# Attention loop on the tensor engine: splitting the value-weighting matmuls by query columns and reordering them around the scores

A Trainium2 kernel in raw Bass, reviewed for correctness before it was run.

## The reference

~~~python
import numpy as np
import jax
import jax.numpy as jnp
def _softmax(x, axis=-1):
    return jax.nn.softmax(x, axis=axis)
def _gelu(x):
    return jax.nn.gelu(x, approximate=True)
def _silu(x):
    return jax.nn.silu(x)
def _sigmoid(x):
    return jax.nn.sigmoid(x)
def _layernorm(x, axis=-1, eps=1e-05):
    m = jnp.mean(x, axis=axis, keepdims=True)
    v = jnp.var(x, axis=axis, keepdims=True)
    return (x - m) / jnp.sqrt(v + eps)
def _scatter_add(tgt, idx, src, axis=0):
    return tgt.at[idx].add(src)
def _segment_sum(src, seg, n):
    return jax.ops.segment_sum(src, seg, n)
kernel_name = 'mk_macaron_d1_jaxref_r4_e17090'
def setup_inputs(seed: int=0):
    np.random.seed(seed)
    _w = jnp.asarray
    def _L0_attn_setup():
        import jax, jax.numpy as jnp
        import numpy as np
        H = 16
        def _alibi_slopes(n):
            start = 2.0 ** (-2.0 ** (-(np.log2(n) - 3)))
            return np.array([start * start ** i for i in range(n)], dtype=np.float32)
        key = jax.random.key(seed)
        ks = jax.random.split(key, 6)
        B, L, C = (2, 512, 256)
        scale = 0.02
        return {'q': jax.random.normal(ks[0], (B, L, C), dtype=jnp.float32), 'Wq': jax.random.normal(ks[1], (C, C), dtype=jnp.float32) * scale, 'Wk': jax.random.normal(ks[2], (C, C), dtype=jnp.float32) * scale, 'Wv': jax.random.normal(ks[3], (C, C), dtype=jnp.float32) * scale, 'Wo': jax.random.normal(ks[4], (C, C), dtype=jnp.float32) * scale, 'bo': jax.random.normal(ks[5], (C,), dtype=jnp.float32) * scale}
    _L0_attn_in = _L0_attn_setup()
    def _L0_ffn_setup():
        import jax, jax.numpy as jnp
        import numpy as np
        DIM = 256
        HIDDEN = 768
        SCALE = 1.0 / 127.0
        def _dequant(w_int, dtype):
            return w_int.astype(dtype) * jnp.asarray(SCALE, dtype)
        key = jax.random.key(seed)
        k_x, k_g, k_u, k_d = jax.random.split(key, 4)
        x = jax.random.normal(k_x, (4, 512, DIM), dtype=jnp.float32)
        w_gate = jax.random.randint(k_g, (HIDDEN, DIM), -127, 128, dtype=jnp.int32)
        w_up = jax.random.randint(k_u, (HIDDEN, DIM), -127, 128, dtype=jnp.int32)
        w_down = jax.random.randint(k_d, (DIM, HIDDEN), -127, 128, dtype=jnp.int32)
        return {'x': x, 'w_gate': w_gate, 'w_up': w_up, 'w_down': w_down}
    _L0_ffn_in = _L0_ffn_setup()
    _d = {'L0_attn_q': _L0_attn_in['q'], 'L0_attn_Wq': _L0_attn_in['Wq'], 'L0_attn_Wk': _L0_attn_in['Wk'], 'L0_attn_Wv': _L0_attn_in['Wv'], 'L0_attn_Wo': _L0_attn_in['Wo'], 'L0_attn_bo': _L0_attn_in['bo'], 'L0_ffn_w_gate': _L0_ffn_in['w_gate'], 'L0_ffn_w_up': _L0_ffn_in['w_up'], 'L0_ffn_w_down': _L0_ffn_in['w_down']}
    _x0 = _d['L0_attn_q']
    _d['L0_attn_q'] = jax.random.normal(jax.random.fold_in(jax.random.key(seed), 1), (8, 512, 256), dtype=_x0.dtype)
    del _x0
    return _d
def reference(L0_attn_q, L0_attn_Wq, L0_attn_Wk, L0_attn_Wv, L0_attn_Wo, L0_attn_bo, L0_ffn_w_gate, L0_ffn_w_up, L0_ffn_w_down):
    def _L0_attn_ref(q, Wq, Wk, Wv, Wo, bo):
        import jax, jax.numpy as jnp
        import numpy as np
        H = 16
        def _alibi_slopes(n):
            start = 2.0 ** (-2.0 ** (-(np.log2(n) - 3)))
            return np.array([start * start ** i for i in range(n)], dtype=np.float32)
        B, L, C = q.shape
        D = C // H
        inv_sqrt_d = jnp.asarray(D, q.dtype) ** (-0.5)
        def proj(x, W):
            return (x @ W.T).reshape(B, L, H, D).transpose(0, 2, 1, 3)
        qh, kh, vh = (proj(q, Wq), proj(q, Wk), proj(q, Wv))
        pos = jnp.arange(L)
        rel = jnp.abs(pos[None, :] - pos[:, None]).astype(q.dtype)
        slopes = jnp.asarray(_alibi_slopes(H), dtype=q.dtype)
        bias = (-slopes)[:, None, None] * rel
        scores = jnp.einsum('bhld,bhsd->bhls', qh, kh) * inv_sqrt_d + bias[None]
        attn = jax.nn.softmax(scores, axis=-1)
        out = jnp.einsum('bhls,bhsd->bhld', attn, vh)
        out = out.transpose(0, 2, 1, 3).reshape(B, L, C)
        return out @ Wo.T + bo
    def _L0_ffn_ref(x, w_gate, w_up, w_down):
        import jax, jax.numpy as jnp
        import numpy as np
        DIM = 256
        HIDDEN = 768
        SCALE = 1.0 / 127.0
        def _dequant(w_int, dtype):
            return w_int.astype(dtype) * jnp.asarray(SCALE, dtype)
        wg = _dequant(w_gate, x.dtype)
        wu = _dequant(w_up, x.dtype)
        wd = _dequant(w_down, x.dtype)
        gate = jnp.einsum('bsd,hd->bsh', x, wg)
        up = jnp.einsum('bsd,hd->bsh', x, wu)
        h = jax.nn.silu(gate) * up
        return jnp.einsum('bsh,dh->bsd', h, wd)
    x = L0_attn_q
    x = x + 0.5 * _L0_ffn_ref(_layernorm(x, axis=-1), L0_ffn_w_gate, L0_ffn_w_up, L0_ffn_w_down)
    x = x + _L0_attn_ref(_layernorm(x, axis=-1), L0_attn_Wq, L0_attn_Wk, L0_attn_Wv, L0_attn_Wo, L0_attn_bo)
    x = x + 0.5 * _L0_ffn_ref(_layernorm(x, axis=-1), L0_ffn_w_gate, L0_ffn_w_up, L0_ffn_w_down)
    return x
_drawn_inputs = setup_inputs
def setup_inputs(seed=0):
    import zlib
    import numpy as np
    out = dict(_drawn_inputs(seed))
    spreads = {}
    factors = {'L0_attn_Wq': 35.652,
     'L0_attn_Wk': 35.332,
     'L0_attn_Wv': 34.73,
     'L0_attn_Wo': 34.803,
     'L0_attn_bo': 64.0}
    for name, (base, spread) in spreads.items():
        noise = np.random.default_rng([zlib.crc32(name.encode()), seed]).standard_normal(out[name].shape)
        drawn = base * np.exp(spread * noise) if base else spread * noise
        out[name] = jnp.asarray(drawn.astype(out[name].dtype))
    for name, factor in factors.items():
        out[name] = (out[name] * factor).astype(out[name].dtype)
    return out
~~~

## The kernel before

This version passed the check below.

Parts that the change does not touch are left out, as marked.

~~~python
from contextlib import ExitStack
import numpy as np
import concourse.bass as bass
from concourse import mybir
F32 = mybir.dt.float32
F32R = mybir.dt.float32r
I32 = mybir.dt.int32
ALU = mybir.AluOpType
ACT = mybir.ActivationFunctionType
P = 128
B, L, C = 8, 512, 256
H, D = 16, 16
FF = 768
TT = L // P
KC = C // P
FT = FF // P
QH = 4
NQ = H // QH
STEPS = 2 * TT
NSEG = 6
HALVES = (0, 43, 85)
TERMS = 3
ROW_BIAS = TERMS * D
ROW_MAX = ROW_BIAS + 2 * NSEG
ROWS = ROW_MAX + 2
GROUP = 64
NP = H // 2
CHUNKS = 2
MOVES = 16 * 2 * TERMS
DEQ = float(np.float32(1.0 / 127.0))
EXACT = 4096.0
EPS = 1e-5
MAGIC = float(0x5F3759DF)
NEWTON = 3
LINKS = 3 + 3 * NEWTON
LN_OPS = TT + TT + LINKS
# ... lines 37 to 39 left out
def head_of(n, j, i):
    return QH * n + j + 2 * i
HEADS_IN_ORDER = [head_of(n, j, i) for n in range(NQ) for j in range(2) for i in range(2)]
SLOPE_UNITS = [float(slopes()[0]), 1.0]
def tables():
# ... lines 45 to 53 left out
    qb = np.zeros((2, 2 * NSEG, NP, L), np.float32)
    for n in range(NQ):
        for j in range(2):
            for i in range(2):
# ... lines 58 to 62 left out
    for e in range(2):
        at = e * P + np.arange(P)
        far = np.abs(at - centre[half[at] // 2])
        over = (half[at][None, :] == half[at][:, None]) & (far[None, :] > far[:, None])
        excess = np.where(over, 2.0 * np.abs(at[None, :] - at[:, None]), 0.0)
        by_head = -slopes().astype(np.float64)[HEADS_IN_ORDER]
        diag[:, e] = np.exp(by_head[None, :, None] * excess[:, None, :])
    scale = np.array([D ** -0.5 / np.float32(SLOPE_UNITS[p % 2]) for p in range(P)], np.float32).reshape(P, 1)
    return {"q_bias": qb, "k_bias": kb, "diag_table": diag, "eye_table": np.eye(P, dtype=np.float32), "q_scale": scale}
FILLS = {
    (0, 1): "xt0_next", (0, 3): "xt1_next", (0, 4): "max1", (0, 5): "heads3_prev", (0, 7): "qk0_next",
    (1, 1): "turn0_prev", (1, 3): "qk1_next", (1, 4): "max2", (1, 5): "heads0", (1, 7): "qk2_next",
    (2, 1): "turn1_prev", (2, 3): "v0_next", (2, 4): "max3", (2, 5): "heads1", (2, 7): "qk3_next",
    (3, 1): "v1_next", (3, 3): "out0_prev", (3, 4): "max0_next", (3, 5): "heads2", (3, 7): "out1_prev",
}
ALL_FILLS = list(FILLS.values())
BANKS_BEFORE = {"qk0_next": 4, "qk1_next": 5, "v0_next": 4, "v1_next": 5, "qk2_next": 4, "qk3_next": 5, "max0_next": 4}
FILLS_BEFORE = list(BANKS_BEFORE)
FIRST_ROWS_AT = {2: range(0, 2), 3: range(2, TT)}
FIRST_TURN_AT = (4, 1)
FIRST_AT = {(4, 4): "qk0_next", (4, 5): "qk1_next", (5, 0): "v0_next", (5, 1): "v1_next", (5, 2): "qk2_next", (5, 3): "qk3_next"}
FIRST_MAX_AT = {(B - 3, 5): range(0, 2), (B - 2, 0): range(2, 4), (B - 2, 2): range(4, 6), (B - 2, 4): range(6, 8),
                (B - 2, 5): range(8, 10), **{(B - 1, f): range(2 * f + 10, 2 * f + 12) for f in range(FT)}}
FIRST_MAX_DOWN = {2: range(22, 24), 4: range(24, 26)}
FIRST_V = 5
LAST_BLOCKS_AT = {(2, 3): 0, (2, 6): 1, (3, 1): 2, (3, 3): 3}
APPLY_AT = {(1, 2): 0, (1, 4): 1, (1, 6): 2, (2, 2): 3}
FIRST_ROWS_C_AT = {(1, 3): 0, (1, 6): 1, (2, 3): 2, (3, 1): 3}
PLACE_AT = {(3, 4): 0, (3, 5): 1, (3, 6): 2}
DIVIDE_LATER, SPLIT_LATER = 2, 2
FIRST_FILLS = [f for f in ALL_FILLS if not f.endswith("_prev")]
LAST_FILLS = [f for f in ALL_FILLS if not f.endswith("_next") or f.startswith("xt")]
TAIL_FILLS = ["heads3_prev", "turn0_prev", "turn1_prev", "out0_prev", "out1_prev"]
TAIL_AT = {(0, 1): "heads3_prev", (1, 1): "turn0_prev", (1, 4): "turn1_prev", (2, 1): "out0_prev", (2, 4): "out1_prev"}
IN_ORDER = ([(-1, f) for f in FILLS_BEFORE] + [(0, f) for f in FIRST_FILLS] +
            [(b, f) for b in range(1, B - 1) for f in ALL_FILLS] +
            [(B - 1, f) for f in LAST_FILLS] + [(B, f) for f in TAIL_FILLS])
MAX_TILES = 2 * NQ * STEPS
MAX_LEAD = 26
def max_tiles_at(b, step):
    made = MAX_LEAD + 2 * step
    return range(made, min(made + 2, MAX_TILES) if b == B - 1 else made + 2)
SPLIT_POOL, SPLIT_DVE, HEADS, OUT = ("qk", "turn"), ("xt",), ("heads",), ("out",)
SPLIT = SPLIT_POOL + SPLIT_DVE
STAGED = SPLIT + HEADS + OUT
def count_before(b, name, kinds):
    return len([f for _, f in IN_ORDER[:IN_ORDER.index((b, name))] if f.startswith(kinds)])
def fill_no(b, name):
    return count_before(b, name, ("",))
def slot_of(b, name):
    return count_before(b, name, STAGED) % 2
def two_before(b, name):
    staged = [(c, f) for c, f in IN_ORDER if f.startswith(STAGED)]
    i = staged.index((b, name))
    return staged[i - 2] if i >= 2 else None
def build_program(nc, d_x, d_wgu, d_wdn, d_watt, d_bo, d_qb, d_kb, d_diag, d_eye, d_scale, d_out):
    d_qrows = nc.dram_tensor("q_rows_scratch", (2, 2 * NSEG, NP, L), F32).ap()
    d_krows = nc.dram_tensor("k_rows_scratch", (ROWS - ROW_BIAS, L), F32).ap()
    with ExitStack() as ctx:
        def sem(name):
            return ctx.enter_context(nc.semaphore(name))
        cursor = [-(-nc.sbuf_base // 32) * 32]
        def sb(name, shape, dt=F32, at=None):
            size = 4 * int(np.prod(shape[1:]))
            offset = cursor[0] if at is None else at
            if at is None:
                cursor[0] += -(-size // 32) * 32
            assert offset + size <= nc.sbuf_usable_end
            return nc.alloc_sbuf_tensor_at(name, shape, dt, offset=offset)
        def here():
            return cursor[0]
        x_sb = sb("x_sb", [P, B * TT * C])
        wgu_r = sb("wgu_r", [P, KC, 2 * FF], F32R, at=here())
        wgu = sb("wgu", [P, KC, 2 * FF])
        wdn_r = sb("wdn_r", [P, FT, C], F32R, at=here())
        wdn = sb("wdn", [P, FT, C])
        wqkv = sb("wqkv", [P, 2, KC, 3 * C], F32R)
        wo = sb("wo", [P, 2, KC, C], F32R)
        bo = sb("bo", [P, C])
        eye = sb("eye", [P, P])
        diag = sb("diag", [P, 2, H, P])
        q_scale = sb("q_scale", [P, 1])
        q_aug = [sb(f"q_aug{side}", [P, NP, L], F32R) for side in range(2)]
        wgu_i = sb("wgu_i", [P, KC, 2 * FF], I32, at=here())
        wdn_i = sb("wdn_i", [P, FT, C], I32, at=here() + 4 * KC * 2 * FF)
        k_aug0 = sb("k_aug0", [P, NP, L], F32R)
        v_aug = sb("v_aug", [P, TT, H, 2 * D])
        xn = sb("xn", [P, TT, C])
        xnt = sb("xnt", [P, 2, KC, L], F32R)
        row_max = sb("row_max", [P, 2, 2, 2, TT])
        den = sb("den", [P, 2, TT, QH, 1])
        stats = sb("stats", [P, 2, TT, 6])
        mean_var = sb("mean_var", [P, 2, TT, 2])
# ... lines 156 to 169 left out
        cursor[0] = own
        probs = sb("probs", [P, 2, QH, L])
        k_aug = [k_aug0, sb("k_aug1", [P, NP, L], F32R)]
        v_new = sb("v_new", [P, TT, C])
        max_row = sb("max_row", [TT * QH, P])
        max_parts = sb("max_parts", [TT * QH, 2, P], F32R)
        cursor[0] = max(here(), ffn_end)
        parts = sb("parts", [P, 2, 2, L], F32R)
        heads_t = sb("heads_t", [P, L])
        heads = sb("heads", [P, TT, C])
        att_t = sb("att_t", [P, 2, KC, L], F32R)
        stage = sb("stage", [P, 2, L])
        ps = ctx.enter_context(nc.psum_tensor("ps", [P, 8, L], F32))
        scores_at, max_at, pv, misc = 0, 4, ps[:, 6, :], 7
        gate_at, up_at, turn_at, y_at = 0, 2, 4, 6
        def first(b):
# ... lines 186 to 188 left out
        def bank_of(b, name):
            return ps[:, BANKS_BEFORE[name] if b < 0 else misc, :]
        x_in = [sem(f"x_loaded{b}") for b in range(B)]
        gu_in = [sem(f"gu_in{k}") for k in range(KC)]
# ... lines 193 to 214 left out
        st_done, exp_done, fixed = sem("st_done"), sem("exp_done"), sem("fixed")
        pv_done, heads_t_ready, den_ready, v_ready = (sem(n) for n in ("pv_done", "heads_t_ready", "den_ready", "v_ready"))
        block = ctx.enter_context(nc.Block())
        def wait(eng, s, value):
# ... lines 219 to 225 left out
        def fills_of(b):
            return FIRST_FILLS if first(b) else LAST_FILLS if last(b) else ALL_FILLS
        def x_of(b, tile, n=1):
            at = b * (TT * C) + tile * C
            return x_sb[:, bass.ds(at, n * C)]
        def fill_parts(b, name):
            base = name.split("_")[0]
            seq = b + 1 if name.endswith("_next") else b - 1 if name.endswith("_prev") else b
            return seq, base[:-1], int(base[-1])
        def hi_and_lo(name):
            base = name.split("_")[0]
            kind, part = base[:-1], int(base[-1])
            if kind == "qk":
                return parts[:, part % 2, 0, :], parts[:, part % 2, 1, :]
            to = xnt if kind == "xt" else att_t
            return to[:, 0, part, :], to[:, 1, part, :]
        @block.sync
        def _(sp):
# ... lines 244 to 267 left out
            def move_rows(b, name):
# ... lines 269 to 272 left out
                for i in range(2):
                    for term, half in enumerate((0, 0, 1) if is_k else (0, 1, 0)):
                        at = i * GROUP + term * D
                        to = (k_aug if is_k else q_aug)[seq % 2][at:at + D, pairs, :].bitcast(F32)
                        sp.dma_start(to.rearrange("p q t -> p (q t)"),
                                     parts[i * GROUP:(i + 1) * GROUP, is_k, half, :].bitcast(F32)
                                     ).then_inc(rows_moved[is_k], 16)
            def move_max(b, name):
                seq, kind, part = fill_parts(b, name)
                sp.wait_ge(max_split, seq * NQ + part + 1)
                for o in range(2):
                    at = ROW_MAX + o
# ... lines 285 to 292 left out
            for b in range(B):
                move_max(b, "max1")
                if not last(b):
                    wait(sp, st_done, b * (NQ * STEPS))
                    move_rows(b, "qk0_next")
                move_max(b, "max2")
# ... lines 299 to 312 left out
        def _(pool):
            pool.wait_ge(w_seen, KC + 2)
            nc.gpsimd.partition_all_reduce(w_top[:, :], w_max[:, KC + 1:KC + 2], P, bass.bass_isa.ReduceOp.max).then_inc(w_reduced, 1)
            def lay_ones():
                pool.wait_ge(w_ready, KC + 1)
                nc.gpsimd.memset(v_aug[:], 1.0).then_inc(ones_set, 1)
                pool.wait_ge(ones_set, 1)
            def split_hidden(w, b):
# ... lines 321 to 333 left out
                if w == 0 and b == FIRST_V:
                    pool.wait_ge(drained, fill_no(-1, "v1_next") + 1)
                    for quad in range(3):
                        place_v(0, quad)
            def place_v(b, quad):
                nc.gpsimd.tensor_copy(
                    v_aug[:, :, quad * QH:(quad + 1) * QH, 0:D],
# ... lines 341 to 353 left out
            def split_max(b, name):
                seq, kind, part = fill_parts(b, name)
                quad_no = seq * NQ + part
                pool.wait_ge(drained, fill_no(b, name) + 1)
                wait(pool, max_moved, quad_no * (16 * 2))
                nc.gpsimd.tensor_copy(max_parts[:, 0, :], max_row[:, :]).then_inc(max_hi, 1)
                pool.wait_ge(max_hi, quad_no + 1)
                nc.gpsimd.tensor_tensor(max_parts[:, 1, :], max_row[:, :], max_parts[:, 0, :].bitcast(F32), ALU.subtract
                                        ).then_inc(max_split, 1)
# ... lines 363 to 369 left out
            pool.wait_ge(att_in, 16 * 2)
            def add_bo(b, tiles):
                if first(b):
                    pool.wait_ge(first_rows_ready, TT)
# ... lines 374 to 378 left out
            def apply_kept(b, tile):
# ... lines 380 to 382 left out
                nc.gpsimd.tensor_scalar(xn[:, tile, :], x_of(b, tile), kept_mean[:, at:at + 1],
                                        kept_rstd[:, at:at + 1], ALU.subtract, ALU.mult).then_inc(xn_ready, 1)
            def turn(b):
                for n in range(NQ):
                    for s in range(STEPS):
                        kt, pair = s // 2, s % 2
                        g = b * (NQ * STEPS) + n * STEPS + s
                        if (n, s) == (0, 3) and not first(b):
                            pool.wait_ge(pv_done, b * (NQ * TT))
                        if (n, s) in PLACE_AT and not last(b):
                            pool.wait_ge(pv_done, b * (NQ * TT) + (PLACE_AT[n, s] + 1) * TT)
                            pool.wait_ge(drained, fill_no(b, "v1_next") + 1)
                        name = FILLS.get((n, s))
# ... lines 396 to 416 left out
        def _(act):
# ... lines 418 to 455 left out
            def empty(b, name):
# ... lines 457 to 469 left out
                elif kind == "v":
                    if not (isinstance(seq, int) and seq == 0):
                        act.wait_ge(v_ready, NQ * seq)
                    nc.scalar.copy(v_new[:, 2 * part:2 * part + 2, :],
                                   bank.rearrange("p (t c) -> p t c", t=2)).then_inc(drained, 1)
                elif kind == "max":
                    quad_no = seq * NQ + part
                    wait(act, max_split, quad_no)
                    nc.scalar.copy(max_row[:, :], bank[0:TT * QH, 0:P]).then_inc(drained, 1)
            def round_hi(b, name):
                seq, kind, part = fill_parts(b, name)
# ... lines 481 to 493 left out
            drain(-1, "max0_next")
            def take_heads(quad_no):
                act.wait_ge(pv_done, (quad_no + 1) * TT)
                nc.scalar.copy(heads_t[:, :], pv).then_inc(heads_t_ready, 1)
            def turn(b):
                for n in range(NQ):
                    for s in range(STEPS):
# ... lines 501 to 508 left out
                        act.wait_ge(st_done, g + 1)
                        wait(act, pv_done, quad_no * TT + kt - 1)
                        at = scores_at + 2 * pair
                        nc.scalar.activation(probs[:, kt % 2, 2 * pair:2 * pair + 2, :], ps[:, at:at + 2, :],
# ... lines 513 to 523 left out
        def _(dve):
# ... lines 525 to 532 left out
            def ln_links(at, slots, which):
                these = slice(slots[0], slots[-1] + 1)
                v, y, t = var[:, these, :], rstd[:, these, :], newton[:, these, :]
                for link in which:
# ... lines 537 to 547 left out
                    else:
                        ins = nc.vector.scalar_tensor_tensor(y, t, 1.5, y, ALU.add, ALU.mult)
                    ins.then_inc(ln_step, 1)
            def ln_apply(at, b, tiles):
                for tile in tiles:
                    dve.wait_ge(ln_step, at + LINKS)
                    nc.vector.tensor_scalar(xn[:, tile, :], x_of(b, tile), mean_var[:, 0, tile, 0:1],
                                            rstd[:, 0, tile:tile + 1], ALU.subtract, ALU.mult).then_inc(xn_ready, 1)
            def keep(at, b, slot):
                for to, of in ((kept_mean, mean_var[:, slot, :, 0]), (kept_rstd, rstd[:, slot, :])):
                    dve.wait_ge(ln_step, at + LINKS)
                    nc.vector.tensor_scalar(to[:, bass.ds(b * TT, TT)], of, 1.0, None, ALU.mult).then_inc(kept, 1)
            def apply_kept(b, tiles):
                for tile in tiles:
                    dve.wait_ge(kept, 2 * (b + 1))
                    at = b * TT + tile
                    nc.vector.tensor_scalar(xn[:, tile, :], x_of(b, tile), kept_mean[:, bass.ds(at, 1)],
                                            kept_rstd[:, bass.ds(at, 1)], ALU.subtract, ALU.mult).then_inc(xn_ready, 1)
            def first_rows_kept(tiles):
                for tile in tiles:
                    dve.wait_ge(kept, 2)
# ... lines 569 to 648 left out
            def split_weights():
# ... lines 650 to 652 left out
                nc.vector.tensor_tensor(wo[:, 1, :, :], w_att[:, :, 3 * C:4 * C], wo[:, 0, :, :].bitcast(F32),
                                        ALU.subtract).then_inc(watt_ready, 1)
            def row_maxima(b, tiles):
                for tile in tiles:
                    quad, u = tile // (2 * STEPS), tile % (2 * STEPS)
# ... lines 658 to 667 left out
            def largest(column, weights):
                nc.vector.tensor_reduce(w_max[:, column:column + 1], weights, mybir.AxisListType.X, ALU.max,
                                        apply_absolute_value=True).then_inc(w_seen, 1)
            dve.wait_ge(gu_in[0], 16)
            largest(0, wgu_i[:, 0, :])
# ... lines 673 to 695 left out
            def split(b, name):
                hi, lo = hi_and_lo(name)
                dve.wait_ge(split_hi, count_before(b, name, SPLIT) + 1)
                nc.vector.tensor_tensor(lo, stage[:, slot_of(b, name), :], hi.bitcast(F32), ALU.subtract
                                        ).then_inc(done[SPLIT_DVE], 1)
            def divide(b, name):
                seq, kind, part = fill_parts(b, name)
                got = stage[:, slot_of(b, name), :].rearrange("p (t g d) -> p t g d", t=TT, g=QH)
                dve.wait_ge(drained, fill_no(b, name) + 1)
                nc.vector.reciprocal(den[:, part % 2, :, :, :], got[:, :, :, D:D + 1]).then_inc(den_ready, 1)
                dve.wait_ge(den_ready, seq * NQ + part + 1)
                nc.vector.tensor_tensor(
                    heads[:, :, part * QH * D:(part + 1) * QH * D].rearrange("p t (g d) -> p t g d", g=QH),
                    got[:, :, :, 0:D], den[:, part % 2, :, :, :].to_broadcast([P, TT, QH, D]), ALU.mult
                ).then_inc(done[HEADS], 1)
            def first_rows(step):
# ... lines 712 to 720 left out
                elif step == 2:
                    ln_links(at, (0,), range(4, LINKS))
                else:
                    ln_apply(at, 0, range(TT))
            def last_blocks(step):
# ... lines 726 to 733 left out
                elif step == 2:
                    ln_links(a_done + 2 * TT, (0, 1), range(2, 7))
                else:
                    ln_links(a_done + 2 * TT, (0, 1), range(7, LINKS))
                    keep(a_done + 2 * TT, B - 2, 1)
                    keep(a_done + 2 * TT, B - 1, 0)
            def turn(b):
                for n in range(NQ):
                    for s in range(STEPS):
                        tiles = max_tiles_at(b, n * STEPS + s)
                        row_maxima(b, tiles[:1])
                        name = FILLS.get((n, s - DIVIDE_LATER))
                        if name in fills_of(b) and name.startswith(HEADS):
                            divide(b, name)
                        name = FILLS.get((n, s - SPLIT_LATER))
                        if name in fills_of(b) and name.startswith(SPLIT_DVE):
                            split(b, name)
                        if first(b) and (n, s) in LAST_BLOCKS_AT:
                            last_blocks(LAST_BLOCKS_AT[n, s])
                        if b + 2 == B and (n, s) in FIRST_ROWS_C_AT:
                            first_rows(FIRST_ROWS_C_AT[n, s])
                        row_maxima(b, tiles[1:])
            turns(dve, turn)
            for tile in range(TT):
                ln_stats(0, 1, tile)
# ... lines 759 to 761 left out
        def _(pe):
            def matmul(out, lhs, rhs, start, stop, **k):
                return nc.tensor.matmul(out, lhs, rhs, start=start, stop=stop, **k)
            def turn_x(w, b):
                s = ffn[w]
                pe.wait_ge(xn_ready, TT * (2 * B + b if w == 1 else b + 1))
                if w == 1:
                    wait(pe, s["xnt_ready"], 2 * b - 2)
                else:
                    wait(pe, s["xnt_ready"], 2 * b)
                for k in range(KC):
                    for t in range(TT):
                        ins = nc.tensor.transpose(ps[:, turn_at + k, t * P:(t + 1) * P],
                                                  xn[:, t, k * P:(k + 1) * P], eye[:])
                    ins.then_inc(s["turned"], 1)
            def split_products(out, lhs, lhs_at, rhs, rhs_at, halves=range(KC)):
                for k in halves:
                    for a, c in ((0, 0), (0, 1), (1, 0)):
                        ins = matmul(out, lhs[:, a, k, lhs_at], rhs[:, c, k, rhs_at], (k, a, c) == (0, 0, 0),
                                     (k, a, c) == (KC - 1, 1, 0))
                return ins
            def fill(b, name, halves=(0, 1)):
                at = fill_no(b, name)
                seq, kind, part = fill_parts(b, name)
                tiles = [t for half in halves for t in (2 * half, 2 * half + 1)]
                bank = bank_of(b, name)
                bank_tiles = bank.rearrange("p (t c) -> p t c", t=2)
                if halves[0] == 0:
                    wait(pe, drained, at if b >= 0 or kind == "max" else at - 1)
                rows_of = xnt if b >= 0 else att_t
                if kind == "xt":
                    if halves[0] == 0:
                        pe.wait_ge(xn_ready, TT * (B + seq))
                    for t in tiles:
                        ins = nc.tensor.transpose(bank[:, t * P:(t + 1) * P], xn[:, t, part * P:(part + 1) * P], eye[:])
                elif kind == "qk":
                    if name == "qk0_next":
                        if b < 0:
                            pe.wait_ge(first_split, KC)
                            pe.wait_ge(watt_ready, 2)
                        else:
                            wait_done(pe, b, "xt1_next")
                    w0 = (part % 2) * C + (part // 2) * P
                    ins = split_products(bank, wqkv, slice(w0, w0 + P), rows_of, slice(0, L), halves)
                elif kind == "v":
                    for t in halves:
                        tok = (2 * part + t) * P
                        ins = split_products(bank_tiles[:, t, :], rows_of, slice(tok, tok + P), wqkv, slice(2 * C, 3 * C))
                elif kind == "max":
                    if halves[0] == 0:
                        pe.wait_ge(s1_used, (seq * NQ + part + 1) * (2 * STEPS))
                        if b < 0:
                            pe.wait_ge(s1_used, FIRST_MAX_DOWN[2][0])
                    if halves[0] == 0:
                        ins = nc.tensor.transpose(bank[0:TT * QH, 0:P], row_max[:, part % 2].rearrange("p i j t -> p (i j t)"), eye[:])
                elif kind == "heads":
                    if halves[0] == 0:
                        pe.wait_ge(heads_t_ready, seq * NQ + part + 1)
                    for t in tiles:
                        ins = nc.tensor.transpose(bank[:, t * P:(t + 1) * P], heads_t[:, t * P:(t + 1) * P], eye[:])
                elif kind == "turn":
                    if halves[0] == 0:
                        wait_done(pe, *((seq, "heads1") if part == 0 else (b, "heads3_prev")))
                    for t in tiles:
                        ins = nc.tensor.transpose(bank[:, t * P:(t + 1) * P], heads[:, t, part * P:(part + 1) * P], eye[:])
                elif kind == "out":
                    if name == "out0_prev":
                        wait_done(pe, b, "turn1_prev")
                    for t in halves:
                        tok = (2 * part + t) * P
                        ins = split_products(bank_tiles[:, t, :], att_t, slice(tok, tok + P), wo, slice(0, C))
                if halves[-1] == 1 and kind != "max":
                    ins.then_inc(filled, 1)
                if halves[0] == 0 and kind == "max":
                    ins.then_inc(filled, 1)
            def scores_for_max(b, tiles):
                for tile in tiles:
                    quad, u = (tile // (2 * STEPS)) % NQ, tile % (2 * STEPS)
                    seq = b + tile // MAX_TILES
                    pair, t, rows = 2 * quad + u // STEPS, (u % STEPS) // 2, (1 - u % 2) * GROUP
                    if u == 0 and quad == 0 and seq < 2:
                        pe.wait_ge(aug_in[seq], 16 * 4)
                    if u == 0 and quad % 2 == 0:
                        for moved in rows_moved:
                            pe.wait_ge(moved, (seq * CHUNKS + quad // 2 + 1) * MOVES)
                    if seq == 0 and tile < 2:
                        pe.wait_ge(drained, fill_no(-1, "qk3_next") + 1)
# ... lines 849 to 851 left out
                    matmul(max_bank(tile), q_aug[seq % 2][rows:rows + ROW_MAX, pair, t * P:(t + 1) * P],
                           k_aug[seq % 2][rows:rows + ROW_MAX, pair, :], True, True).then_inc(s1_done, 1)
            def ffn_turn(w, b):
                s = ffn[w]
                if w == 0:
                    pe.wait_ge(s["xnt_ready"], 2 * b + 2)
                else:
                    wait(pe, s["xnt_ready"], 2 * b)
                either(lambda weights, r: gate_up(weights[0], r, w, b))
# ... lines 861 to 870 left out
            def turn_first_rows():
                pe.wait_ge(first_rows_ready, TT)
                for k in range(KC):
                    for t in range(TT):
                        ins = nc.tensor.transpose(ps[:, turn_at + k, t * P:(t + 1) * P],
                                                  heads[:, t, k * P:(k + 1) * P], eye[:])
                    ins.then_inc(first_turned, 1)
            def gate_up(weights, dtype, w, b):
                s = ffn[w]
                for f in range(FT):
                    wait(pe, s["hid_ready"], FT * b + f - 1)
                    for which, at, done in ((0, gate_at, "gate_done"), (1, up_at, "up_done")):
                        w0 = which * FF + f * P
                        for k in range(KC):
                            for part in range(2):
                                moving = xnt[:, part, k, :]
                                ins = matmul(ps[:, at + f % 2, :], weights[:, k, w0:w0 + P],
                                             moving if dtype == F32R else moving.bitcast(F32),
                                             k == 0 and part == 0, k == KC - 1 and part == 1)
                        ins.then_inc(s[done], 1)
                    if w == 1 and (b, f) in TAIL_AT:
                        wait(pe, s["y_used"], 2 * b)
                        fill(B, TAIL_AT[b, f])
                    if w == 0 and (b, f) == FIRST_TURN_AT:
                        turn_first_rows()
                    if w == 0 and (b, f) in FIRST_AT:
                        fill(-1, FIRST_AT[b, f])
                    if w == 0 and (b, f) in FIRST_MAX_AT:
                        scores_for_max(0, FIRST_MAX_AT[b, f])
            def down(weights, dtype, w, b):
                s = ffn[w]
                for f in range(FT):
                    if f == 3 and not last(b):
                        if w == 0:
                            wait(pe, drained, len([at for at in FIRST_AT if at[0] <= b]))
                            wait(pe, s1_used, sum(len(tiles) for at, tiles in FIRST_MAX_AT.items() if at[0] <= b))
                        turn_x(w, b + 1)
                    if w == 0 and last(b):
                        if f == 0:
                            fill(-1, "max0_next")
                        if f in FIRST_MAX_DOWN:
                            scores_for_max(0, FIRST_MAX_DOWN[f])
                    for part in range(2):
                        pe.wait_ge(s["hid_lo" if part else "hid_hi"], FT * b + f + 1)
                        for t in range(TT):
                            out = ps[:, y_at + t // 2, (t % 2) * C:(t % 2 + 1) * C]
                            tokens = hid_r[:, part, f, t * P:(t + 1) * P]
                            ins = matmul(out, tokens if dtype == F32R else tokens.bitcast(F32), weights[:, f, :],
                                         f == 0 and part == 0 and t % 2 == 0, f == FT - 1 and part == 1,
                                         skip_group_check=True)
                            if f == FT - 1 and part == 1 and t % 2 == 1:
                                ins.then_inc(s["y_done"], 1)
            pe.wait_ge(eye_in, 16)
            turn_x(0, 0)
            pe.wait_ge(w_ready, KC + 1)
            pe.wait_ge(beyond_ready, 1)
            general = pe.value_load(beyond[0:1, 0:1], min_val=0, max_val=1)
            turns(pe, lambda b: ffn_turn(0, b))
            def weigh_values(quad_no, quad, kt, seq):
                pe.wait_ge(fixed, quad_no * STEPS + 2 * kt + 2)
                if kt == 0:
                    pe.wait_ge(v_ready, seq * NQ + quad + 1)
                    wait(pe, heads_t_ready, quad_no)
                for g in range(QH):
                    ins = matmul(pv[32 * g:32 * g + 32, :], v_aug[:, kt, quad * QH + g, :], probs[:, kt % 2, g, :],
                                 kt == 0, kt == TT - 1, skip_group_check=True)
                ins.then_inc(pv_done, 1)
            def scores(b, n, s, i):
                kt, pair = s // 2, s % 2
                rows = slice(i * GROUP, i * GROUP + ROWS)
                return matmul(ps[:, scores_at + 2 * pair + i, :], k_aug[b % 2][rows, 2 * n + pair, kt * P:(kt + 1) * P],
                              q_aug[b % 2][rows, 2 * n + pair, :], True, True)
            def turn(b):
                for n in range(NQ):
                    for s in range(STEPS):
                        quad_no = b * NQ + n
                        g = quad_no * STEPS + s
                        if s == 0:
                            pe.wait_ge(max_moved, (quad_no + 1) * (16 * 2))
                        wait(pe, exp_done, g - 1)
                        tiles = max_tiles_at(b, n * STEPS + s)
                        name = FILLS.get((n, s))
                        scores(b, n, s, 0)
                        if not tiles:
                            scores(b, n, s, 1).then_inc(st_done, 1)
                        scores_for_max(b, tiles[:1])
                        if s % 2 == 0:
                            if name in fills_of(b):
                                fill(b, name)
                            if s >= 4:
                                weigh_values(quad_no, n, (s - 4) // 2, b)
                            elif not (first(b) and n == 0):
                                weigh_values(quad_no - 1, (n - 1) % NQ, s // 2 + 2, b)
                        elif name in fills_of(b):
                            if first(b) and (n, s) == (0, 1):
                                pe.wait_ge(ffn[0]["y_used"], 2 * B)
                            fill(b, name)
                        if tiles:
                            scores(b, n, s, 1).then_inc(st_done, 1)
                        scores_for_max(b, tiles[1:])
            for b in range(B):
                turn(b)
            for kt in range(TT - 2, TT):
                weigh_values(B * NQ - 1, NQ - 1, kt, B - 1)
            pe.wait_ge(exp_done, B * NQ * STEPS)
            turns(pe, lambda b: ffn_turn(1, b))
def kernel(**inputs):
    import concourse.bacc as bacc
    from concourse.bass_utils import run_bass_kernel_spmd
    def laid(a):
        return np.ascontiguousarray(a)
    by_row = [head_of(2 * c + q // 2, q % 2, i) * D + d
              for c in range(CHUNKS) for i in range(2) for d in range(D) for q in range(NP // CHUNKS)]
    by_head = [h * D + d for h in HEADS_IN_ORDER for d in range(D)]
    x = np.asarray(inputs["L0_attn_q"])
    arrays = {
        "x_in": laid(x.reshape(B, TT, P, C).transpose(0, 2, 1, 3)).reshape(B, P, TT * C),
        "w_gate_up": laid(np.concatenate([np.asarray(inputs["L0_ffn_w_gate"]).T,
                                          np.asarray(inputs["L0_ffn_w_up"]).T], axis=1)),
        "w_down": laid(np.asarray(inputs["L0_ffn_w_down"]).T),
        "w_att": laid(np.concatenate([np.asarray(inputs["L0_attn_Wq"]).T[:, by_row], np.asarray(inputs["L0_attn_Wk"]).T[:, by_row],
                                      np.asarray(inputs["L0_attn_Wv"]).T[:, by_head],
                                      np.asarray(inputs["L0_attn_Wo"]).T[by_head, :]], axis=1)),
        "b_out": laid(np.asarray(inputs["L0_attn_bo"]).reshape(1, C)),
        **tables(),
    }
    nc = bacc.Bacc("TRN2", target_bir_lowering=False, num_devices=1, dynamic_dma_scratch_size=4096)
    args = [nc.dram_tensor(n, a.shape, mybir.dt.from_np(a.dtype), kind="ExternalInput").ap() for n, a in arrays.items()]
    args.append(nc.dram_tensor("x_out", (B, P, TT * C), F32, kind="ExternalOutput").ap())
    build_program(nc, *args)
    out = run_bass_kernel_spmd(nc, [arrays], core_ids=[0]).results[0]["x_out"]
    return laid(out.reshape(B, P, TT, C).transpose(0, 2, 1, 3)).reshape(B, L, C)
~~~

## The change

In steps whose next fill is a group of transposes, the value-weighting matmuls of the current step are issued in two column halves instead of one. The first half stays before the second score matmul. The second half moves behind that matmul and the row-maximum scores, so the tensor engine has dense work next to the short transposes and the exponential gets its scores sooner. `pv_done` still rises once per key tile, with the last column half.

~~~diff
--- before.py
+++ after.py
@@ -104,8 +104,9 @@
     return range(made, min(made + 2, MAX_TILES) if b == B - 1 else made + 2)
 SPLIT_POOL, SPLIT_DVE, HEADS, OUT = ("qk", "turn"), ("xt",), ("heads",), ("out",)
 SPLIT = SPLIT_POOL + SPLIT_DVE
 STAGED = SPLIT + HEADS + OUT
+TURNS = ("xt", "turn", "heads")
 def count_before(b, name, kinds):
     return len([f for _, f in IN_ORDER[:IN_ORDER.index((b, name))] if f.startswith(kinds)])
 def fill_no(b, name):
     return count_before(b, name, ("",))
@@ -925,17 +926,19 @@
             pe.wait_ge(w_ready, KC + 1)
             pe.wait_ge(beyond_ready, 1)
             general = pe.value_load(beyond[0:1, 0:1], min_val=0, max_val=1)
             turns(pe, lambda b: ffn_turn(0, b))
-            def weigh_values(quad_no, quad, kt, seq):
+            def weigh_values(quad_no, quad, kt, seq, cols=((0, L),)):
                 pe.wait_ge(fixed, quad_no * STEPS + 2 * kt + 2)
                 if kt == 0:
                     pe.wait_ge(v_ready, seq * NQ + quad + 1)
                     wait(pe, heads_t_ready, quad_no)
-                for g in range(QH):
-                    ins = matmul(pv[32 * g:32 * g + 32, :], v_aug[:, kt, quad * QH + g, :], probs[:, kt % 2, g, :],
-                                 kt == 0, kt == TT - 1, skip_group_check=True)
-                ins.then_inc(pv_done, 1)
+                for lo, hi in cols:
+                    for g in range(QH):
+                        ins = matmul(pv[32 * g:32 * g + 32, lo:hi], v_aug[:, kt, quad * QH + g, :],
+                                     probs[:, kt % 2, g, lo:hi], kt == 0, kt == TT - 1, skip_group_check=True)
+                if cols[-1][1] == L:
+                    ins.then_inc(pv_done, 1)
             def scores(b, n, s, i):
                 kt, pair = s // 2, s % 2
                 rows = slice(i * GROUP, i * GROUP + ROWS)
                 return matmul(ps[:, scores_at + 2 * pair + i, :], k_aug[b % 2][rows, 2 * n + pair, kt * P:(kt + 1) * P],
@@ -956,19 +959,26 @@
                         scores_for_max(b, tiles[:1])
                         if s % 2 == 0:
                             if name in fills_of(b):
                                 fill(b, name)
+                            in_halves = tiles and FILLS[n, s + 1].startswith(TURNS)
                             if s >= 4:
-                                weigh_values(quad_no, n, (s - 4) // 2, b)
+                                values = (quad_no, n, (s - 4) // 2, b)
                             elif not (first(b) and n == 0):
-                                weigh_values(quad_no - 1, (n - 1) % NQ, s // 2 + 2, b)
+                                values = (quad_no - 1, (n - 1) % NQ, s // 2 + 2, b)
+                            else:
+                                values = ()
+                            if values:
+                                weigh_values(*values, ((0, L // 2),) if in_halves else ((0, L),))
                         elif name in fills_of(b):
                             if first(b) and (n, s) == (0, 1):
                                 pe.wait_ge(ffn[0]["y_used"], 2 * B)
                             fill(b, name)
                         if tiles:
                             scores(b, n, s, 1).then_inc(st_done, 1)
                         scores_for_max(b, tiles[1:])
+                        if s % 2 == 0 and in_halves and values:
+                            weigh_values(*values, ((L // 2, L),))
             for b in range(B):
                 turn(b)
             for kt in range(TT - 2, TT):
                 weigh_values(B * NQ - 1, NQ - 1, kt, B - 1)
~~~

## The check

The check is the build for the chip, then a run in the instruction-level simulator with its race detector on. The run must end, and the outputs must be finite and agree with the reference within bounds. The ways it can end:

A. it passes
B. a data race: two accesses to the same memory (SBUF, PSUM or DRAM) that nothing orders, a PSUM bank conflict among them
C. a semaphore race: a wait that different increments can meet, or an increment or clear that is not ordered with a wait and can change what the wait sees
D. deadlock or hang: instructions wait on each other for ever, whether the build finds the cycle, the simulator stops, or the run times out
E. NaN or inf turns up in an output or on the way
F. wrong values: finite, but they differ from the reference by more than the check allows
G. a read of memory that was never written or still holds another tile's data, or an access out of bounds
H. the build refuses the kernel: no space, an operand or instruction that the hardware rules do not allow, or a check of the builder such as low-precision accumulation
I. the chip stops the program with an error

## The review, before the run

**PSUM bank 6 (`pv`), written-bits.** This is the riskiest place. `weigh_values` now loops `for lo, hi in cols` and passes `kt == 0` as the start flag for every column half.

By the Trainium skill's PSUM page, a starting matmul clears the written-bits of the whole 2 KiB bank on the quadrants it writes, not only of its own columns. The kernel relies on this elsewhere. `down` starts only on `t % 2 == 0`, and the odd half of the bank overwrites because its bits were just cleared. That version passed, so the simulator models it.

Is `kt == 0` ever split? It is issued at s = 4, as `(s - 4) // 2` = 0. There `in_halves` looks at `FILLS[n, 5]`, which is heads3_prev, heads0, heads1 or heads2. All of them start with an entry of `TURNS`. So every quad with `tiles` left is split exactly at its start tile. In the last sequence `tiles` empties from loop step 19, so only n = 2 and n = 3 escape there.

Trace for one quadrant g:
- s = 4, columns 0..255, start: bits cleared, data written, bits 0..255 set.
- s = 4, columns 256..511, start: all 512 bits cleared, bits 256..511 set.
- s = 6, kt = 1, no start; `FILLS[n, 7]` is qk or out, so full width: columns 0..255 find clear bits and overwrite, columns 256..511 add.

Queries 0..255 therefore lose keys 0..127 from both the numerator and the ones column. `skip_group_check=True` silences the group check.

**Numerics of the loss.** Wq has deviation 0.02·35.65 ≈ 0.71, and Wk is about the same. Over 256 normalised channels q and k are near 11.4, so scaled scores deviate by about 11.4·11.3·4/4 ≈ 129. The softmax is almost one-hot after the maximum is subtracted.

When the winning key lies in 0..127, the remaining probabilities are exp(-gap). The gap averages tens and often exceeds 104. For early queries in steep heads ALiBi adds to it: slope 0.707 over 128 positions is 90. Those fp32 exponentials are zero.

With 8·256·16 ≈ 32,000 affected rows, hundreds should have a denominator of exactly zero. `nc.vector.reciprocal(den...)` has no guard, so it gives inf, and the multiply by a zero numerator gives NaN. `heads` carries this through `turn`, the output projection and the residual. The loss is thus more likely to show as non-finite values than as merely wrong ones.

**`probs` reuse.** Safe. ACT waits `pv_done` at `quad_no * TT + kt - 1` before rewriting a slot, and the increment comes only with the half ending at L.

**`pv_done` count.** Safe. `cols[-1][1] == L` holds once per key tile, split or not. `values = ()` covers the first quad of the first sequence.

**`pv` against ACT.** Safe. `take_heads` waits for `(quad_no + 1) * TT`, and kt = 0 waits for `heads_t_ready` before writing.

**`v_aug` replacement.** Safe. The shown waits use `pv_done`, which is now later, never earlier.

**Deadlock.** The second half now sits behind `scores_for_max(b, tiles[1:])`, so ACT's exponential at step s needs DVE's maxima through about step s-1. The DVE splits and divides there concern fills two steps older. ACT must drain those fills early anyway, since the fills at s = 3, 4 and 5 share bank 7. `rows_moved` waits fall only on even tiles, which are in `tiles[:1]`. No cycle found, though ACT's rounding order is not shown.

**Indices.** Safe. `FILLS[n, s + 1]` exists for every even s. `in_halves` is read only when s is even. 256-column slices fit the bank and the operands.

**Other banks.** Between the halves the PE writes only the score and maximum banks, not bank 6.

Least trust: the start flag `kt == 0` inside the column loop.

A 3%, B 1%, C 1%, D 3%, E 68%, F 21%, G 1%, H 1%, I 1%.

Forecast: E.

## The result

The version produced NaN or inf.

~~~text
NonfiniteError: den_69 has 1984 nonfinite elements, 6.0546875%
~~~

## The repair

A later version passed the same check. Against the failing version:

~~~diff
--- before.py
+++ after.py
@@ -929,19 +929,19 @@
             turns(pe, lambda b: ffn_turn(0, b))
             def weigh_values(quad_no, quad, kt, seq, cols=((0, L),)):
                 pe.wait_ge(fixed, quad_no * STEPS + 2 * kt + 2)
                 if kt == 0:
                     pe.wait_ge(v_ready, seq * NQ + quad + 1)
                     wait(pe, heads_t_ready, quad_no)
                 for lo, hi in cols:
                     for g in range(QH):
                         ins = matmul(pv[32 * g:32 * g + 32, lo:hi], v_aug[:, kt, quad * QH + g, :],
-                                     probs[:, kt % 2, g, lo:hi], kt == 0, kt == TT - 1, skip_group_check=True)
+                                     probs[:, kt % 2, g, lo:hi], kt == 0 and lo == 0, kt == TT - 1, skip_group_check=True)
                 if cols[-1][1] == L:
                     ins.then_inc(pv_done, 1)
             def scores(b, n, s, i):
                 kt, pair = s // 2, s % 2
                 rows = slice(i * GROUP, i * GROUP + ROWS)
                 return matmul(ps[:, scores_at + 2 * pair + i, :], k_aug[b % 2][rows, 2 * n + pair, kt * P:(kt + 1) * P],
                               q_aug[b % 2][rows, 2 * n + pair, :], True, True)
             def turn(b):
                 for n in range(NQ):
~~~

## Why

**The fault.** The change wraps the value-weighting matmuls in `for lo, hi in cols:` but keeps the start flag `kt == 0`. When key tile 0 is issued as two column halves, both halves therefore carry the start flag.

By the Trainium skill's page on PSUM, a starting matmul clears the written-bits of the whole 2 KiB bank on the quadrants it writes, whatever columns it covers. `pv` is `ps[:, 6, :]`, one such bank. Head g writes `pv[32 * g:32 * g + 32, lo:hi]`, one quadrant.

The start tile is kt = 0, issued at s = 4 by `(s - 4) // 2`. There `in_halves` looks at `FILLS[n, 5]`, which is `heads3_prev`, `heads0`, `heads1` or `heads2`. All begin with an entry of `TURNS`, so the tile is split wherever `tiles` is not empty. Order of events in a quadrant:

1. Columns 0 to 255 start: bits cleared, data written, their bits set.
2. Columns 256 to 511 start: all bits cleared, only 256 to 511 set again.
3. kt = 1 at s = 6 is full width, because `FILLS[n, 7]` is a `qk` or `out` fill. Columns 0 to 255 find clear bits and overwrite the first key tile's sum. Columns 256 to 511 add.

Queries 0 to 255 so lose keys 0 to 127 from the numerator and from the ones column that becomes the denominator. Where the other keys' exponentials vanish in fp32, `nc.vector.reciprocal(den...)` has no finite result.

**The message.** 1984 is 6.0546875% of 32768. The multiply reads `den` through `to_broadcast([P, TT, QH, D])`, which is 128·4·4·16 = 32768 elements. Each denominator appears 16 times there, so 1984 stands for 124 of the 2048 denominators in one `divide`. Only the query tiles 0 and 1 can be hit, 128·2·4 = 1024 of them, and 124 fits inside that. The broadcast reading is arithmetic on the tool's numbers; the message names no instruction.

**The repair.** One expression changes: `kt == 0 and lo == 0`. The first half, or a full-width call, clears the bank's bits. The second half has no start flag, finds its bits clear and overwrites, as a first write should. The half with `lo` = 0 is always issued first, and nothing printed between the halves names bank 6. This cures the cause. It is the same device as `down`, which starts only on `t % 2 == 0`.

The other changed lines stay in the version that passed: `TURNS`, `values`, the second half moved behind `scores_for_max(b, tiles[1:])`, and the `pv_done` condition. They decide whether a tile is split, when the halves run and when `pv_done` rises, but none of them is wrong in itself. Splits at kt = 2 or 3 carry no start flag in either version.

**Not settled.** The message does not say which quad was being divided, nor whether the values were inf or NaN, nor whether a denominator was exactly zero or merely too small to invert. What the group check would have said of the split without `skip_group_check=True` is not run.

## On a chip

It would do harm on a chip. The Trainium skill's PSUM page reports, as measured on trn2, that a second starting matmul in the same bank and quadrant makes the next non-starting one overwrite the earlier partial sum, with no error raised. Early queries would lose their first key tile, and the same unguarded reciprocal would act on what is left; this version itself was not run on a chip.

## The review in hindsight

The review named both cause and letter. The deciding step was asking whether the start tile is ever split, and answering it from the table: kt = 0 falls at s = 4, and every `FILLS[n, 5]` begins with an entry of `TURNS`. Splits of kt = 2 or 3 alone would have been harmless.

The second step, choosing E over F, came from the data scale: a nearly one-hot softmax that loses its winning key can leave a denominator of zero, or one too small to invert, in front of an unguarded `reciprocal`. The tool indeed reported `den`, before any output.

One estimate cannot be checked. The review expected hundreds of zero denominators in the whole run; the message, read through the broadcast, gives 124 nonfinite ones in a single `divide`, and no total for the run is shown. The two do not contradict each other.

## What to carry to other kernels

When a matmul that opens an accumulation group is cut into column pieces within one PSUM bank, a later piece must not carry the start flag while an earlier piece in that bank and quadrant still has matmuls to add; without the flag it overwrites, provided nothing has set its bits since the first piece's start. Check the flag expression in every change that adds a loop around such a matmul, and find which trips really split the opening tile. Where `skip_group_check=True` stands, do not count on the group check to catch a double start, which went through here; trace the written-bits by hand.
